# A change to a kernel

A Trainium2 kernel in raw Bass. Each change is traced through the code before it is run; then its result is given, and at the end why.

## The inputs

From the reference program:

~~~python
kernel_name = 'mk_audio_tower_d1_tok_audfeat512_r4_2a58a2'
~~~

The reference program's inputs, by name, type and shape:

~~~text
x: float32 [128, 750, 32]
L0_tok_W: float32 [512, 128]
L0_tok_b: float32 [128]
L0_attn_Wq: float32 [8, 128, 64]
L0_attn_Wk: float32 [8, 128, 64]
L0_attn_Wv: float32 [8, 128, 128]
L0_attn_Wlt: float32 [1024, 128]
L0_ffn_Wr: float32 [128, 8]
L0_ffn_br: float32 [8]
L0_ffn_W1: float32 [8, 128, 512]
L0_ffn_b1: float32 [8, 512]
L0_ffn_W2: float32 [8, 512, 128]
L0_ffn_b2: float32 [8, 128]
~~~

## The kernel

This version passes the check below. Parts that the changes do not touch are left out, as marked.

~~~python
from contextlib import ExitStack
import concourse.bass as bass
from concourse import mybir
ALU = mybir.AluOpType
ACT = mybir.ActivationFunctionType
F32 = mybir.dt.float32
F32R = mybir.dt.float32r
I32 = mybir.dt.int32
AX_X = mybir.AxisListType.X
P = 128
B, L, FEAT = 128, 750, 32
PATCH, STRIDE = 16, 8
S = (L - PATCH) // STRIDE + 1
D = 128
H, E = 8, 64
NE, FF = 8, 512
FC = FF // P
EPS = 1e-5
T = B * S
ROW = STRIDE * FEAT
NROW = S + 1
KC = ROW // P
GB = 4
NG = B // GB
GT = GB * S
HH = H // 2
UN = 2 * GB
LAG_T, LAG_M, LAG_V = 2, 3, 7
CT = 512
NCH = T // CT
RT = CT // P
NT = T // P
AC = H * D // P
# ... lines 34 to 39 left out
RING = 8
LAG_H, LAG_R, LAG_Y = 1, 2, 3
# ... lines 42 to 44 left out
def at_least(eng, sem, value):
    if isinstance(value, int) and value <= 0:
        return
    eng.wait_ge(sem, value)
def back(g, k, lag):
    k -= lag
    while k < 0:
        g, k = g - 1, k + UN
    return g, k
def exists(g):
    return not isinstance(g, int) or 0 <= g < NG
def build(nc, x, tok_w, tok_b, wq, wk, wv, wlt, wr, br, w1, b1, w2, b2, out):
# ... lines 57 to 63 left out
    with ExitStack() as ctx, nc.allow_non_contiguous_dma("biases once"):
        def sb(name, shape, dt=F32, stack=ctx):
            return stack.enter_context(nc.sbuf_tensor(name, shape, dt))
        def sem(name):
            return ctx.enter_context(nc.semaphore(name))
        ident = sb("ident", [P, P])
        center = sb("center", [P, P])
        average = sb("average", [P, P])
        ones = sb("ones", [P, P])
        before = sb("before", [P, P])
        wlt_h = sb("wlt_h", [P, AC, D], F32R)
# ... lines 75 to 80 stand in the diff
        before_r = sb("before_r", [P, P], F32R)
        ones_r = sb("ones_r", [P, P], F32R)
        power = sb("power", [P, GB])
# ... lines 84 to 95 stand in the diff
        xT = sb("xT", [P, KC, GB, NROW], stack=first)
        hT = sb("hT", [D, GT], stack=first)
        sqA = sb("sqA", [D, GT], stack=first)
        hcA = sb("hcA", [D, GT], stack=first)
        varA = sb("varA", [S, GB], stack=first)
        rstdA = sb("rstdA", [S, GB], stack=first)
        diag = sb("diag", [S, GB, S], stack=first)
# ... lines 103 to 109 stand in the diff
        expo = sb("expo", [S, 2, HH, S], stack=first)
# ... lines 111 to 120 stand in the diff
        padi = sb("padi", [1, NE], I32)
        whosei = sb("whosei", [1, TILES + 12], I32)
# ... lines 123 to 130 stand in the diff
        sqB = sb("sqB", [D, CT], stack=second)
        hcB = sb("hcB", [D, CT], stack=second)
        varB = sb("varB", [P, RT], stack=second)
        rstdB = sb("rstdB", [P, 2, RT], stack=second)
        lg = sb("lg", [P, RT, NE], stack=second)
        eq = sb("eq", [P, RT, NE], stack=second)
        key = sb("key", [P, RT, NE], stack=second)
        one1 = sb("one1", [P, RT, NE], stack=second)
        one2 = sb("one2", [P, RT, NE], stack=second)
        mask = sb("mask", [P, RT, NE], F32R, stack=second)
        place = sb("place", [P, RT, NE], stack=second)
        top = sb("top", [P, 8, RT], stack=second)
# ... lines 143 to 171 left out
        bank = [ctx.enter_context(nc.psum_tensor(f"bank{i}", [P, 512], F32)) for i in range(8)]
        front_ps, score_ps, probT_ps, mix_ps, val_ps = bank[0:2], bank[2:4], bank[4:6], bank[6], bank[7]
        turn_ps, proj_ps, tok_ps, res_ps, count_ps, hc_ps, var_ps = bank[0:2], bank[2], bank[3], bank[4], bank[5], bank[6], bank[7]
        xt_ps, hid_ps, back_ps, y_ps = bank[0], bank[1:3], bank[3:5], bank[5:7]
        ws_small, ws_tok, ws_qk, ws_v, ws_lt, ws_1, ws_2 = (sem(n) for n in (
            "ws_small", "ws_tok", "ws_qk", "ws_v", "ws_lt", "ws_1", "ws_2"))
        cs = sem("cs")
        qkT_done, qkT_kept, pair_done, pair_kept = (sem(n) for n in ("qkT_done", "qkT_kept", "pair_done", "pair_kept"))
        split_lt, split_12, split_b2, b2_moved = (sem(n) for n in ("split_lt", "split_12", "split_b2", "b2_moved"))
        x_in = [sem("x_in0"), sem("x_in1")]
# ... lines 182 to 194 stand in the diff
            "aT_done", "aTh_kept", "aTl_kept", "proj_done", "h1_kept"))
        hc2_done, sq2_kept, hcs2_kept, var2_done, var2_kept, rstd2_kept = (sem(n) for n in (
            "hc2_done", "sq2_kept", "hcs2_kept", "var2_done", "var2_kept", "rstd2_kept"))
        lg_done, route, mask_kept, gap_kept, gapexp_kept, count_done, posi_kept = (sem(n) for n in (
            "lg_done", "route", "mask_kept", "gap_kept", "gapexp_kept", "count_done", "posi_kept"))
        tok_done, trow1_kept, trow2_kept, res_done, res_kept, goal_kept = (sem(n) for n in (
            "tok_done", "trow1_kept", "trow2_kept", "res_done", "res_kept", "goal_kept"))
        scattered = [sem("scattered0"), sem("scattered1")]
        passed = sem("passed")
        table, pads_in, b1_in = sem("table"), sem("pads_in"), sem("b1_in")
        tile_in = [sem(f"tile_in{i}") for i in range(RING)]
        xt_done, xh_kept, xl_kept, goal_read = (sem(n) for n in ("xt_done", "xh_kept", "xl_kept", "goal_read"))
        hid_done, pre_kept, back_done, hidh_kept, hidl_kept, y_done, y_kept = (sem(n) for n in (
            "hid_done", "pre_kept", "back_done", "hidh_kept", "hidl_kept", "y_done", "y_kept"))
        y_out = [sem(f"y_out{i}") for i in range(4)]
# ... lines 210 to 215 stand in the diff
            mm(dst, wh, vh, start=start, stop=False)
            mm(dst, wh, vl, start=False, stop=False)
            return mm(dst, wl, vh, start=False, stop=stop)
# ... lines 219 to 252 left out
        def tile_experts(eng, i):
            sl = slice(RING * i, RING * i + 12) if isinstance(i, int) else bass.ds(RING * i, 12)
# ... lines 255 to 264 left out
        def first_part_over(eng):
            eng.wait_ge(h_out, 16 * NG)
            for half in (0, 1):
                eng.wait_ge(val_out[half], 16 * NG)
        @block.sync
        def _(sp):
# ... lines 271 to 277 stand in the diff
                    src = x_rows[g * GB:(g + 1) * GB, 0:NROW * ROW]
                else:
                    src = x_rows[bass.ds(g * GB, GB), 0:NROW * ROW]
                sp.dma_start(xin[:, q], src.rearrange("b (r c) -> r b c", c=ROW)).then_inc(x_in[q], 16)
            def store_h(g):
                at_least(sp, h_kept, g + 1)
                dst = h_dram[:, g * GT:(g + 1) * GT] if isinstance(g, int) else h_dram[:, bass.ds(g * GT, GT)]
                sp.dma_start(dst, hT[:]).then_inc(h_out, 16)
# ... lines 286 to 288 left out
            def step(g, k, i, q):
# ... lines 290 to 294 left out
                gv, h = back(g, k, LAG_V)
                if h % HH == HH - 1 and exists(gv):
                    half = h // HH
                    at_least(sp, val_kept, H * gv + h + 1)
                    dst = ax_in[gv * GB:(gv + 1) * GB] if isinstance(gv, int) else ax_in[bass.ds(gv * GB, GB)]
# ... lines 300 to 306 stand in the diff
                if isinstance(c, int):
# ... lines 308 to 316 stand in the diff
                    load_a(c + 2, i + 1, q)
            steps_second(sp, chunk)
            sp.wait_ge(table, 1)
            sp.dma_start(b1b[:], b1.rearrange("e f -> (e f)").partition_broadcast(P)).then_inc(b1_in, 16)
            sp.wait_ge(pads_in, 16 * (NE + SPARE))
            for half in (0, 1):
                sp.wait_ge(scattered[half], 16 * 2 * RT * ((NCH + 1 - half) // 2))
# ... lines 324 to 331 left out
            def rows(ap, c, first):
                sl = slice(first + c * CT, first + (c + 1) * CT) if isinstance(c, int) else bass.ds(c * CT + first, CT)
# ... lines 334 to 341 left out
        def _(pool):
# ... lines 343 to 357 left out
                                     base=0, pattern=[[-1, P]], channel_multiplier=1))
            const(pool.affine_select(out=before[:], in_=before[:], compare_op=ALU.is_gt, fill=0.0, base=0,
                                     pattern=[[1, P]], channel_multiplier=-1))
            assert count[0] == 9
            for e in range(NE):
# ... lines 363 to 369 stand in the diff
                pool.tensor_tensor(low, src, high.bitcast(F32), ALU.subtract).then_inc(split_12, 1)
            def scale_prob(g, k):
                n = UN * g + k
# ... lines 373 to 375 left out
                nc.gpsimd.tensor_tensor(prob[:, k % 2], expo[:, k % 2],
                                        inv[:, k % 2].unsqueeze(2).to_broadcast([S, HH, S]), ALU.mult).then_inc(prob_kept, 1)
            def root(g):
                at_least(pool, var_kept, g + 1)
                at_least(pool, diag_kept, g)
                nc.gpsimd.tensor_tensor(rstdA[:], varA[:], power[0:S, :], ALU.pow).then_inc(rstd_kept, 1)
            def low_xn(g, q):
                at_least(pool, xnh_kept, g + 1)
                at_least(pool, z_done, H * g)
# ... lines 385 to 391 stand in the diff
                if exists(g):
# ... lines 393 to 418 stand in the diff
                ins.then_inc(goal_kept, 1)
                pool.wait_ge(goal_kept, laid[0])
            lay(pool.iota(base[:], pattern=[[ROOM, NE]], base=0, channel_multiplier=0,
# ... lines 422 to 447 left out
            def scatter(c, q, choice):
                if choice == 0:
                    pool_waits((goal_kept, LAID + 2 * c + 2), (trow1_kept, c + 1), (posi_kept, c + 1))
                else:
                    pool_waits((trow2_kept, c + 1))
                for r in range(RT):
                    pool.indirect_dma_start(
                        out=sorted_dram, out_offset=bass.IndirectOffsetOnAxis(ap=posi[:, q, choice, r:r + 1], axis=0),
# ... lines 456 to 467 stand in the diff
            pool.wait_ge(table, 1)
            for half in (0, 1):
                pool.wait_ge(scattered[half], 16 * 2 * RT * ((NCH + 1 - half) // 2))
# ... lines 471 to 474 left out
            def tile(n, i, q):
# ... lines 476 to 480 left out
                if is_tile(m):
                    qm = (q - LAG_Y - 1) % RING
# ... lines 483 to 488 left out
        def _(act):
            A = nc.scalar.activation
            act.dma_start(tokb[:], tok_b.rearrange("(d o) -> d o", o=1)).then_inc(ws_small, 16)
            act.dma_start(wrs[:], wr).then_inc(ws_small, 16)
            act.dma_start(brs[:], br.partition_broadcast(P)).then_inc(ws_small, 16)
            act.dma_start(b2raw[:], b2.rearrange("(o e) d -> o (e d)", o=1)).then_inc(ws_small, 16)
# ... lines 495 to 502 stand in the diff
                A(xT[:, c], front_ps[c][:, 0:GB * NROW].rearrange("p (b r) -> p b r", b=GB), ACT.Copy).then_inc(xT_kept, 1)
            def keep_h(g):
                at_least(act, h_done, g + 1)
                at_least(act, hc_done, g)
                at_least(act, h_out, 16 * g)
                A(hT[:], front_ps[0][:, 0:GT], ACT.Identity, bias=tokb[:]).then_inc(h_kept, 1)
            def keep_sq(g):
                at_least(act, hc_done, g + 1)
                at_least(act, var_done, g)
                A(sqA[:], front_ps[1][:, 0:GT], ACT.Square).then_inc(sq_kept, 1)
            def keep_hc(g):
                at_least(act, xnT_kept, g)
                A(hcA[:], front_ps[1][:, 0:GT], ACT.Copy).then_inc(hcs_kept, 1)
            def keep_xnh(g, q):
                at_least(act, xnT_kept, g + 1)
# ... lines 518 to 529 stand in the diff
                    for c in range(KC):
                        keep_xT(g + 1, c)
                if k == 1 and more:
                    keep_h(g + 1)
                gv, h = back(g, k, LAG_V)
                if exists(gv):
                    a = H * gv + h
                    half = h // HH
# ... lines 538 to 540 left out
                    A(val[:, half, :, h % HH, :], val_ps[:, 0:GT].rearrange("f (b i) -> f b i", b=GB),
                      ACT.Copy).then_inc(val_kept, 1)
                if exists(g):
                    n = UN * g + k
                    at_least(act, cent_kept, n + 1)
                    at_least(act, prob_kept, n - 1)
                    A(expo[:, k % 2], cent[:, k % 2], ACT.Exp, scale=1.0 / E).then_inc(exp_kept, 1)
                if k == 1 and more:
                    keep_sq(g + 1)
# ... lines 550 to 570 stand in the diff
                m = AC * c + j
                at_least(act, aT_done, m + 1)
                at_least(act, proj_done, m - 1)
                A(aT_h[:, j % 2], turn_ps[j % 2][:], ACT.Copy).then_inc(aTh_kept, 1)
            def keep_sq2(c):
                at_least(act, hc2_done, c + 1)
                at_least(act, var2_done, c)
                A(sqB[:], hc_ps[:], ACT.Square).then_inc(sq2_kept, 1)
# ... lines 579 to 616 left out
            def send(c, i, q):
                at_least(act, sum2_kept, c + 1)
                sl = slice(c * CT, (c + 1) * CT) if isinstance(c, int) else bass.ds(c * CT, CT)
                act.dma_start(out[sl, :].rearrange("(r p) d -> p r d", p=P), osb[:, q]).then_inc(out_sent[q], 16)
            blocks(act, NCH, FIN, send)
            for q in range(FIN):
                act.wait_ge(out_sent[q], 16 * ((NCH - q + FIN - 1) // FIN))
# ... lines 624 to 642 stand in the diff
            for j in range(2):
                dve.wait_ge(pair_done, j + 1)
                src = bank[4 + j][:].rearrange("p (h d) -> p h d", h=4)
                V.tensor_copy(pair_h[:, 4 * j:4 * j + 4], src).then_inc(qkT_kept, 1)
                dve.wait_ge(qkT_kept, 5 + j)
                ins = V.tensor_tensor(pair_l[:, 4 * j:4 * j + 4], src, pair_h[:, 4 * j:4 * j + 4].bitcast(F32),
                                      ALU.subtract)
            ins.then_inc(pair_kept, 1)
# ... lines 651 to 654 left out
            def keep_diag(g):
                at_least(dve, rstd_kept, g + 1)
                at_least(dve, spread_done, g)
                V.tensor_tensor(diag[:], ident[0:S, 0:S].unsqueeze(1).to_broadcast([S, GB, S]),
                                rstdA[:].unsqueeze(2).to_broadcast([S, GB, S]), ALU.mult).then_inc(diag_kept, 1)
            def keep_xnT(g, q):
                at_least(dve, spread_done, g + 1)
# ... lines 662 to 683 stand in the diff
                    sc = score_ps[k % 2][0:S, 0:GT].rearrange("i (h j) -> i h j", h=HH)
                    at_least(dve, score_done, n + 1)
                    V.tensor_reduce(peak[:, k % 2], sc, AX_X, ALU.max).then_inc(peak_kept, 1)
                    at_least(dve, peak_kept, n + 1)
                    at_least(dve, exp_kept, n - 1)
                    V.tensor_tensor(cent[:, k % 2], sc, peak[:, k % 2].unsqueeze(2).to_broadcast([S, HH, S]),
                                    ALU.subtract).then_inc(cent_kept, 1)
                if exists(g + 1):
# ... lines 692 to 706 stand in the diff
                    if k == 3:
                        keep_xnT(g + 1, 1 - q)
            steps_first(dve, step)
            first_part_over(dve)
            def keep_aTl(c, j):
                at_least(dve, aTh_kept, AC * c + j + 1)
                at_least(dve, proj_done, AC * c + j - 1)
                V.tensor_tensor(aT_l[:, j % 2], turn_ps[j % 2][:], aT_h[:, j % 2].bitcast(F32),
                                ALU.subtract).then_inc(aTl_kept, 1)
            def keep_h1(c, i, q):
                at_least(dve, proj_done, AC * (c + 1))
                if isinstance(c, int):
                    dve.wait_ge(a_in[q], 32 * (c // 2 + 1))
# ... lines 720 to 726 stand in the diff
                V.tensor_scalar(varB[:], var_ps[:, 0:RT], EPS, None, ALU.add).then_inc(var2_kept, 1)
            def keep_trow(c, q):
                at_least(dve, tok_done, c + 1)
# ... lines 730 to 732 left out
                V.tensor_tensor(trow[:, q, 0, :, 0:D], tok_ps[:].rearrange("p (r d) -> p r d", r=RT),
                                rstdB[:, q].unsqueeze(2).to_broadcast([P, RT, D]), ALU.mult).then_inc(trow1_kept, 1)
            NR = 23
            step_no = [0]
            wide = lambda a: a.unsqueeze(2).to_broadcast([P, RT, NE])
            def link(c, ins):
# ... lines 739 to 760 stand in the diff
                at_least(dve, gapexp_kept, c + 1)
                link(c, V.tensor_scalar(top[:, 6], top[:, 3], 1.0, None, ALU.add))
                link(c, V.reciprocal(top[:, 7], top[:, 6]))
                link(c, V.tensor_tensor(top[:, 6], top[:, 7], top[:, 3], ALU.mult))
                dst = wtab[:, :, c * RT:(c + 1) * RT] if isinstance(c, int) else wtab[:, :, bass.ds(c * RT, RT)]
                link(c, V.tensor_copy(dst, top[:, 6:8]))
            def rows_of(c, q):
                at_least(dve, count_done, c + 1)
                dve.wait_ge(goal_kept, SETUP)
                link(c, V.tensor_tensor(place[:], count_ps[:, 64:64 + RT * NE].rearrange("p (r e) -> p r e", r=RT),
                                        base[:].unsqueeze(1).to_broadcast([P, RT, NE]), ALU.add))
                link(c, V.tensor_tensor(base[:], count_ps[:, 128:128 + NE], base[:], ALU.add))
                link(c, V.tensor_tensor(one2[:], one2[:], place[:], ALU.mult))
                link(c, V.tensor_reduce(posf[:, 0], one2[:], AX_X, ALU.add))
                link(c, V.tensor_tensor(one1[:], one1[:], place[:], ALU.mult))
                V.tensor_reduce(posf[:, 1], one1[:], AX_X, ALU.add).then_inc(route, 1)
                assert step_no[0] + 1 == NR, step_no
                at_least(dve, scattered[q], 16 * 2 * RT * (c // 2) if isinstance(c, int) else 8 * 2 * RT * (c - q))
                at_least(dve, route, NR * c + NR)
# ... lines 780 to 800 stand in the diff
                ins.then_inc(route, 1)
                dve.wait_ge(route, NR * NCH + done[0])
            then(V.tensor_copy(padi[:], base[0:1, :]))
            then(V.tensor_tensor(held[:], base[0:1, :], ebase[0:1, :], ALU.subtract))
# ... lines 805 to 855 left out
            def total_of(c, i, q):
                at_least(dve, y_in[q], 32 * (i + 1))
                at_least(dve, out_sent[q], 16 * i)
                for choice, kept in ((0, sum1_kept), (1, sum2_kept)):
                    if choice == 1:
                        at_least(dve, sum1_kept, c + 1)
                    for r in range(RT):
# ... lines 863 to 867 left out
                        ins = V.scalar_tensor_tensor(osb[:, q, r], yin[:, q, choice, r], w, res if choice == 0 else osb[:, q, r],
# ... lines 869 to 873 left out
        def _(pe):
            pe.wait_ge(cs, 9)
            pe.wait_ge(ws_qk, 32)
            for j in range(4):
                for m in range(4):
                    o = (4 * j + m) * E
                    ins = nc.tensor.transpose(bank[j][0:E, m * D:(m + 1) * D], raw[:, o:o + E], ident[:])
                ins.then_inc(qkT_done, 1)
            pe.wait_ge(qkT_kept, 4)
            for j in range(2):
                for m in range(4):
                    h = 4 * j + m
                    qT = raw[0:E, 2048 + h * D:2048 + (h + 1) * D]
                    kT = raw[0:E, 2048 + (H + h) * D:2048 + (H + h + 1) * D]
                    ins = mm(bank[4 + j][:, m * D:(m + 1) * D], qT, kT, start=True, stop=True)
# ... lines 889 to 895 stand in the diff
                    at_least(pe, x_in[q], 16 * (i + 1))
                for b in range(GB):
                    ins = nc.tensor.transpose(front_ps[c][:, b * NROW:(b + 1) * NROW],
                                              xin[:, q, b, c * P:(c + 1) * P], ident[0:NROW, 0:NROW])
                ins.then_inc(xT_done, 1)
            def embed(g):
                at_least(pe, xT_kept, KC * (g + 1))
                n = 0
                for late in (0, 1):
                    for c in range(KC):
                        ins = mm(front_ps[0][:, 0:GT], tokw[:, late * KC + c], xT[:, c, :, late:late + S],
# ... lines 907 to 912 left out
            def variance(g):
                at_least(pe, sq_kept, g + 1)
                for b in range(GB):
                    ins = mm(front_ps[0][0:S, b:b + 1], sqA[:, b * S:(b + 1) * S], average[:, 0:1], start=True, stop=True)
# ... lines 917 to 920 left out
            def turn_xn(g, q):
                at_least(pe, xnT_kept, g + 1)
                for b in range(GB):
                    ins = nc.tensor.transpose(front_ps[1][0:S, b * D:(b + 1) * D], xnT[:, q, b * S:(b + 1) * S], ident[:])
                ins.then_inc(xn_done, 1)
            def make_z(g, h):
                if h == 0:
# ... lines 928 to 934 stand in the diff
                      True, True).then_inc(z_done, 1)
            for c in range(KC):
                turn_x(0, c, 0, 0)
# ... lines 938 to 944 left out
            def step(g, k, i, q):
                more = exists(g + 1)
                if exists(g):
                    n = UN * g + k
                    half, b = k // GB, k % GB
# ... lines 950 to 953 left out
                if more:
# ... lines 955 to 960 left out
                    if k == 4:
                        turn_xn(g + 1, 1 - q)
                    for h in {5: (1,), 6: (3,), 7: (6,)}.get(k, ()):
# ... lines 964 to 972 stand in the diff
                    if k == 1:
                        centre(g + 1)
                    if k == 3:
                        spread(g + 1)
                    for h in {4: (0,), 5: (2,), 6: (4, 5), 7: (7,)}.get(k, ()):
                        make_z(g + 1, h)
                gt, kt = back(g, k, LAG_T)
# ... lines 980 to 986 stand in the diff
                gm, km = back(g, k, LAG_M)
# ... lines 988 to 1001 stand in the diff
                m = AC * c + j
                if j == 0:
                    if isinstance(c, int):
                        pe.wait_ge(a_in[q], 32 * (c // 2 + 1))
                    else:
# ... lines 1007 to 1013 stand in the diff
                if j == 0:
                    at_least(pe, h1_kept, c)
                at_least(pe, aTh_kept, m + 1)
                at_least(pe, aTl_kept, m + 1)
                three(proj_ps[:], wlt_h[:, j], wlt_l[:, j], aT_h[:, j % 2], aT_l[:, j % 2],
                      j == 0, j == AC - 1).then_inc(proj_done, 1)
# ... lines 1020 to 1023 left out
            def variance2(c):
                at_least(pe, sq2_kept, c + 1)
                at_least(pe, var2_kept, c)
                for r in range(RT):
                    ins = mm(var_ps[:, r:r + 1], sqB[:, r * P:(r + 1) * P], average[:, 0:1], start=True, stop=True)
                ins.then_inc(var2_done, 1)
            def logits(c):
                at_least(pe, hcs2_kept, c + 1)
                at_least(pe, posi_kept, c)
                for r in range(RT):
                    ins = mm(count_ps[:, r * NE:(r + 1) * NE], hcB[:, r * P:(r + 1) * P], wrs[:], start=True, stop=True)
# ... lines 1035 to 1045 left out
            def count(c):
# ... lines 1047 to 1052 left out
                for r in range(RT):
                    ins = mm(count_ps[:, 128:128 + NE], ones_r[:], mask[:, r], start=r == 0, stop=r == RT - 1)
# ... lines 1055 to 1060 left out
            def chunk(c, i, q, more):
                for j in range(AC + 1):
# ... lines 1063 to 1073 left out
                        project(c + 1, j - 1)
                    if j == 2:
                        turn_res(c, q)
                    if j == 4:
# ... lines 1078 to 1083 stand in the diff
            experts = {}
            def tile(n, i, q):
                if q == 0:
# ... lines 1087 to 1142 left out
~~~

## The check

Each version is built for the chip and then run in the instruction-level simulator with its race detector on. The run must end, and the outputs must be finite and agree with the reference within bounds. A version can fail by a data race, a semaphore race, a deadlock, NaN or inf, wrong values, a read of memory that it has not written, or a refusal by the build. The simulator fills memory that was never written with NaN and refuses most reads of bytes that still belong to an earlier tile. The race detector takes semaphore waits and drains, with what follows from them, as order. Queue order serves between TensorE's matmuls and transposes, except in the row-tile case below; on another engine it does not order a compute instruction's write after an earlier compute instruction's read, whatever the distance. It also counts as data races, when nothing orders them, two engines on one PSUM bank and 32-partition quadrant, reads included; two matmuls from different row tiles of one tiling mode into one bank and quadrant; and two Pool instructions in which different Q7 cores both read or both write the same 16 partitions, the cores being counted from each operand's start partition. A wait on an engine's compute instruction covers its earlier compute instructions. Most reads of SBUF or PSUM bytes last written under another tensor's name are refused, padding included.

## Change 1, to the kernel above

~~~diff
--- before.py
+++ after.py
@@ -75,6 +75,9 @@
         wlt_l = sb("wlt_l", [P, AC, D], F32R)
         w1_h = sb("w1_h", [D, NE * FF], F32R)
         w1_l = sb("w1_l", [D, NE * FF], F32R)
+        loading = ExitStack()
+        w2raw = sb("w2raw", [P, NE * FC, 2, D], stack=loading)
+        loading.close()
         w2s = sb("w2s", [P, NE * FC, 2, D], F32R)
         wrs = sb("wrs", [D, NE])
         brs = sb("brs", [P, NE])
@@ -84,12 +87,16 @@
         ones2 = sb("ones2", [2, P], F32R)
         b2s = sb("b2s", [2, NE * D], F32R)
         rank = sb("rank", [P, RT, NE])
+        arow0 = sb("arow0", [P, RT, H * D])
+        raw = arow0[:].rearrange("p r n -> p (r n)")
+        hch0 = sb("hch0", [D, CT])
         first = ExitStack()
         tokw = sb("tokw", [P, 2 * KC, D], stack=first)
         tokb = sb("tokb", [D, 1], stack=first)
         pair_h = sb("pair_h", [D, H, D], F32R, stack=first)
         pair_l = sb("pair_l", [D, H, D], F32R, stack=first)
-        wvs = sb("wvs", [D, H, D], stack=first)
+        wv_h = sb("wv_h", [D, H, D], F32R, stack=first)
+        wv_l = sb("wv_l", [D, H, D], F32R, stack=first)
         b2raw = sb("b2raw", [1, NE * D], stack=first)
         b2_l = sb("b2_l", [1, NE * D], F32R, stack=first)
         xin = sb("xin", [NROW, 2, GB, ROW], stack=first)
@@ -103,7 +110,8 @@
         xnT = sb("xnT", [D, 2, GT], stack=first)
         xn_h = sb("xn_h", [D, GT], F32R, stack=first)
         xn_l = sb("xn_l", [D, GT], F32R, stack=first)
-        xn = sb("xn", [S, 2, GB, D], stack=first)
+        xtok_h = sb("xtok_h", [S, 2, GB, D], F32R, stack=first)
+        xtok_l = sb("xtok_l", [S, 2, GB, D], F32R, stack=first)
         z = sb("z", [D, 2, GB, H, S], stack=first)
         peak = sb("peak", [S, 2, HH], stack=first)
         cent = sb("cent", [S, 2, HH, S], stack=first)
@@ -111,10 +119,13 @@
         total = sb("total", [S, 2, HH], stack=first)
         inv = sb("inv", [S, 2, HH], stack=first)
         prob = sb("prob", [S, 2, HH, S], stack=first)
-        probT = sb("probT", [S, 2, HH, S], stack=first)
-        mix = sb("mix", [D, H, GB, S], stack=first)
+        probT_h = sb("probT_h", [S, 2, HH, S], F32R, stack=first)
+        probT_l = sb("probT_l", [S, 2, HH, S], F32R, stack=first)
+        mix_room = w2s[:].rearrange("p a h d -> p (a h d)")
+        mix_h, mix_l = (mix_room[:, j * H * GT:(j + 1) * H * GT].rearrange("d (h b i) -> d h b i", h=H, b=GB)
+                        for j in (0, 1))
         val = sb("val", [D, 2, GB, HH, S], stack=first)
-        raw = sb("raw", [P, 4096], stack=first)
+        wv_raw = val[:].rearrange("d a b h i -> d (a b h i)")[:, 0:H * D].rearrange("d (h f) -> d h f", h=H)
         first.close()
         h1tok = sb("h1tok", [P, NT, D])
         wtab = sb("wtab", [P, 2, NT])
@@ -123,8 +134,8 @@
         wherei = sb("wherei", [1, TILES], I32)
         goals = sb("goals", [P, RING], I32)
         second = ExitStack()
-        arow = sb("arow", [P, 2, RT, H * D], stack=second)
-        hch = sb("hch", [D, 2, CT], stack=second)
+        arow = [arow0, sb("arow1", [P, RT, H * D], stack=second)]
+        hch = [hch0, sb("hch1", [D, CT], stack=second)]
         aT_h = sb("aT_h", [P, 2, CT], F32R, stack=second)
         aT_l = sb("aT_l", [P, 2, CT], F32R, stack=second)
         h1 = sb("h1", [D, 2, CT], stack=second)
@@ -182,13 +193,15 @@
         xT_done, xT_kept, h_done, h_kept, h_out = (sem(n) for n in ("xT_done", "xT_kept", "h_done", "h_kept", "h_out"))
         hc_done, sq_kept, hcs_kept, var_done, var_kept, rstd_kept, diag_kept, spread_done = (sem(n) for n in (
             "hc_done", "sq_kept", "hcs_kept", "var_done", "var_kept", "rstd_kept", "diag_kept", "spread_done"))
-        xnT_kept, xnh_kept, xnl_kept, xn_done, xn_kept = (sem(n) for n in (
-            "xnT_kept", "xnh_kept", "xnl_kept", "xn_done", "xn_kept"))
+        xnT_kept, xnh_kept, xnl_kept, xn_done, xtokh_kept, xtokl_kept = (sem(n) for n in (
+            "xnT_kept", "xnh_kept", "xnl_kept", "xn_done", "xtokh_kept", "xtokl_kept"))
         z_done, z_kept = sem("z_done"), sem("z_kept")
         score_done, peak_kept, cent_kept, exp_kept, total_kept, inv_kept = (sem(n) for n in (
             "score_done", "peak_kept", "cent_kept", "exp_kept", "total_kept", "inv_kept"))
-        prob_kept, probT_done, probT_kept = sem("prob_kept"), sem("probT_done"), sem("probT_kept")
-        mix_done, mix_kept, val_done, val_kept = (sem(n) for n in ("mix_done", "mix_kept", "val_done", "val_kept"))
+        prob_kept, probT_done, probTh_kept, probTl_kept = (sem(n) for n in (
+            "prob_kept", "probT_done", "probTh_kept", "probTl_kept"))
+        mix_done, mixh_kept, mixl_kept, val_done, val_kept = (sem(n) for n in (
+            "mix_done", "mixh_kept", "mixl_kept", "val_done", "val_kept"))
         val_out = [sem("val_out0"), sem("val_out1")]
         a_in = [sem("a_in0"), sem("a_in1")]
         aT_done, aTh_kept, aTl_kept, proj_done, h1_kept = (sem(n) for n in (
@@ -210,6 +223,7 @@
         y_in = [sem(f"y_in{i}") for i in range(FIN)]
         sum1_kept, sum2_kept = sem("sum1_kept"), sem("sum2_kept")
         out_sent = [sem(f"out_sent{i}") for i in range(FIN)]
+        Z_AT = {4: (0,), 5: (1, 2), 6: (3, 4, 5), 7: (6, 7)}
         block = ctx.enter_context(nc.Block())
         mm = nc.tensor.matmul
         def three(dst, wh, wl, vh, vl, start, stop):
@@ -271,7 +285,7 @@
             sp.dma_start(tokw[:], tok_w.rearrange("(c p) d -> p c d", p=P)).then_inc(ws_tok, 16)
             sp.dma_start(raw[:, 0:H * E], wq.rearrange("h d e -> d h e")).then_inc(ws_qk, 16)
             sp.dma_start(raw[:, H * E:2 * H * E], wk.rearrange("h d e -> d h e")).then_inc(ws_qk, 16)
-            sp.dma_start(wvs[:], wv.rearrange("h d f -> d h f")).then_inc(ws_v, 16)
+            sp.dma_start(wv_raw, wv.rearrange("h d f -> d h f")).then_inc(ws_v, 16)
             def load_x(g, i, q):
                 at_least(sp, xT_done, KC * (g - 1))
                 if isinstance(g, int):
@@ -300,7 +314,6 @@
                     sp.dma_start(dst[:, :, half * HH:(half + 1) * HH, :].rearrange("b f h i -> f b (h i)"),
                                  val[:, half].rearrange("f b h i -> f b (h i)")).then_inc(val_out[half], 16)
             steps_first(sp, step)
-            first_part_over(sp)
             def load_a(c, i, q):
                 at_least(sp, aT_done, AC * (c - 1))
                 at_least(sp, h1_kept, c - 1)
@@ -308,9 +321,13 @@
                     rows, cols = ax_rows[c * CT:(c + 1) * CT, :], h_dram[:, c * CT:(c + 1) * CT]
                 else:
                     rows, cols = ax_rows[bass.ds(c * CT, CT), :], h_dram[:, bass.ds(c * CT, CT)]
-                sp.dma_start(arow[:, q], rows.rearrange("(r p) n -> p r n", p=P)).then_inc(a_in[q], 16)
-                sp.dma_start(hch[:, q], cols).then_inc(a_in[q], 16)
+                sp.dma_start(arow[q][:], rows.rearrange("(r p) n -> p r n", p=P)).then_inc(a_in[q], 16)
+                sp.dma_start(hch[q][:], cols).then_inc(a_in[q], 16)
+            sp.wait_ge(split_12, 8)
+            for half in (0, 1):
+                sp.wait_ge(val_out[half], 16 * (CT // GT + 1))
             load_a(0, 0, 0)
+            first_part_over(sp)
             load_a(1, 0, 1)
             def chunk(c, i, q, more):
                 if not isinstance(c, int) or c + 2 < NCH:
@@ -363,7 +380,7 @@
                 const(pool.memset(rank[:, :, e:e + 1], float(NE - e)))
             pool.wait_ge(pair_kept, 1)
             pool.wait_ge(split_lt, 2)
-            pool.dma_start(raw[:], w1.rearrange("e d f -> d e f")).then_inc(ws_1, 16)
+            pool.dma_start(raw, w1.rearrange("e d f -> d e f")).then_inc(ws_1, 16)
             def split(src, high, low, n):
                 pool.tensor_copy(high, src).then_inc(split_12, 1)
                 pool.wait_ge(split_12, n)
@@ -385,7 +402,6 @@
                 nc.gpsimd.tensor_tensor(xn_l[:], xnT[:, q], xn_h[:].bitcast(F32), ALU.subtract).then_inc(xnl_kept, 1)
             root(0)
             low_xn(0, 0)
-            state = {"w": 0}
             def step(g, k, i, q):
                 if k == 2 and exists(g + 1):
                     root(g + 1)
@@ -393,26 +409,15 @@
                     scale_prob(g, k)
                 if k == 3 and exists(g + 1):
                     low_xn(g + 1, 1 - q)
-                if isinstance(g, int) and g in (0, 1) and k in (1, 3, 5, 7):
+                if isinstance(g, int) and g == 0 and k in (1, 3, 5, 7):
                     j = (k - 1) // 2
                     sl = slice(j * 1024, (j + 1) * 1024)
-                    src = raw[:, sl]
-                    if g == 0:
-                        if k == 1:
-                            pool.wait_ge(ws_1, 16)
-                        hi, lo = w1_h[:, sl], w1_l[:, sl]
-                    else:
-                        if k == 1:
-                            pool.wait_ge(ws_2, 16)
-                        hi, lo = w2s[:, 8 * j:8 * j + 8, 0], w2s[:, 8 * j:8 * j + 8, 1]
-                        src = src.rearrange("p (a d) -> p a d", d=D)
-                    state["w"] += 2
-                    split(src, hi, lo, state["w"] - 1)
-                    if g == 0 and k == 7:
-                        pool.wait_ge(split_12, state["w"])
-                        pool.dma_start(raw[:], w2.rearrange("e (c p) d -> p (e c) d", p=P)).then_inc(ws_2, 16)
+                    if k == 1:
+                        pool.wait_ge(ws_1, 16)
+                    split(raw[:, sl], w1_h[:, sl], w1_l[:, sl], 2 * j + 1)
             steps_first(pool, step)
             first_part_over(pool)
+            pool.dma_start(w2raw[:, :, 1], w2.rearrange("e (c p) d -> p (e c) d", p=P)).then_inc(ws_2, 16)
             laid = [0]
             def lay(ins):
                 laid[0] += 1
@@ -456,12 +461,17 @@
                         in_=trow[:, q, choice, r], in_offset=None).then_inc(scattered[q], 16)
             def chunk(c, i, q, more):
                 after_first = not isinstance(c, int) or c > 0
-                if after_first:
-                    scatter(c - 1, 1 - q, 0)
                 root2(c, q)
                 if after_first:
-                    scatter(c - 1, 1 - q, 1)
+                    for choice in (0, 1):
+                        scatter(c - 1, 1 - q, choice)
                 set_goals(c, q)
+                if isinstance(c, int) and c in (1, 2):
+                    if c == 1:
+                        pool.wait_ge(ws_2, 16)
+                    for j in (2 * c - 2, 2 * c - 1):
+                        a = slice(8 * j, 8 * j + 8)
+                        split(w2raw[:, a, 1], w2s[:, a, 0], w2s[:, a, 1], 8 + 2 * j + 1)
             steps_second(pool, chunk)
             for choice in (0, 1):
                 scatter(NCH - 1, (NCH - 1) % 2, choice)
@@ -495,8 +505,6 @@
             act.dma_start(raw[:, 2 * H * E:2 * H * E + AC * D], wlt.rearrange("(c p) d -> p c d", p=P)).then_inc(ws_lt, 16)
             act.wait_ge(ws_small, 4 * 16)
             act.wait_ge(cs, 9)
-            act.wait_ge(split_b2, 2)
-            act.dma_start(b2s[1:2, :].bitcast(F32), b2_l[:].bitcast(F32)).then_inc(b2_moved, 16)
             def keep_xT(g, c):
                 at_least(act, xT_done, KC * g + c + 1)
                 at_least(act, h_done, g)
@@ -518,12 +526,26 @@
                 at_least(act, z_done, H * g)
                 at_least(act, xnl_kept, g)
                 A(xn_h[:], xnT[:, q], ACT.Copy).then_inc(xnh_kept, 1)
+            def keep_xtokh(g, q):
+                at_least(act, xn_done, g + 1)
+                at_least(act, mix_done, UN * (g - 1))
+                A(xtok_h[:, q], front_ps[1][0:S, :].rearrange("t (b d) -> t b d", b=GB), ACT.Copy).then_inc(xtokh_kept, 1)
+            def keep_z(g, h, q):
+                at_least(act, z_done, H * g + h + 1)
+                at_least(act, score_done, UN * (g - 1))
+                A(z[:, q, :, h, :], front_ps[h % 2][:, 0:GT].rearrange("d (b j) -> d b j", b=GB),
+                  ACT.Copy).then_inc(z_kept, 1)
             for c in range(KC):
                 keep_xT(0, c)
             keep_h(0)
             keep_sq(0)
             keep_hc(0)
             keep_xnh(0, 0)
+            keep_xtokh(0, 0)
+            for h in range(H):
+                keep_z(0, h, 0)
+            act.wait_ge(split_b2, 2)
+            act.dma_start(b2s[1:2, :].bitcast(F32), b2_l[:].bitcast(F32)).then_inc(b2_moved, 16)
             def step(g, k, i, q):
                 more = exists(g + 1)
                 if k == 0 and more:
@@ -550,21 +572,26 @@
                     keep_hc(g + 1)
                 if k == 3 and more:
                     keep_xnh(g + 1, 1 - q)
+                if k == 4 and more:
+                    keep_xtokh(g + 1, 1 - q)
+                if more:
+                    for h in Z_AT.get(k, ()):
+                        keep_z(g + 1, h, 1 - q)
                 gt, kt = back(g, k, LAG_T)
                 if exists(gt):
                     n = UN * gt + kt
                     at_least(act, probT_done, n + 1)
                     at_least(act, mix_done, n - 1)
-                    A(probT[:, kt % 2], probT_ps[kt % 2][0:S, 0:GT].rearrange("j (h i) -> j h i", h=HH),
-                      ACT.Copy).then_inc(probT_kept, 1)
+                    A(probT_h[:, kt % 2], probT_ps[kt % 2][0:S, 0:GT].rearrange("j (h i) -> j h i", h=HH),
+                      ACT.Copy).then_inc(probTh_kept, 1)
                 gm, km = back(g, k, LAG_M)
                 if exists(gm):
                     n = UN * gm + km
                     half, b = km // GB, km % GB
                     at_least(act, mix_done, n + 1)
                     at_least(act, val_done, H * gm + HH * half - HH)
-                    A(mix[:, half * HH:(half + 1) * HH, b, :],
-                      mix_ps[:, 0:GT].rearrange("d (h i) -> d h i", h=HH), ACT.Copy).then_inc(mix_kept, 1)
+                    A(mix_h[:, half * HH:(half + 1) * HH, b, :],
+                      mix_ps[:, 0:GT].rearrange("d (h i) -> d h i", h=HH), ACT.Copy).then_inc(mixh_kept, 1)
             steps_first(act, step)
             first_part_over(act)
             def keep_aTh(c, j):
@@ -624,19 +651,7 @@
         @block.vector
         def _(dve):
             V = nc.vector
-            dve.wait_ge(ws_small, 4 * 16)
-            V.tensor_copy(b2s[0:1, :], b2raw[:]).then_inc(split_b2, 1)
-            dve.wait_ge(split_b2, 1)
-            V.tensor_tensor(b2_l[:], b2raw[:], b2s[0:1, :].bitcast(F32), ALU.subtract).then_inc(split_b2, 1)
             dve.wait_ge(cs, 9)
-            V.tensor_copy(ones2[:], ones[0:2, :]).then_inc(split_b2, 1)
-            V.tensor_copy(ones_r[:], ones[:]).then_inc(split_b2, 1)
-            V.tensor_copy(before_r[:], before[:]).then_inc(split_b2, 1)
-            dve.wait_ge(ws_lt, 16)
-            lt = raw[:, 2 * H * E:2 * H * E + AC * D].rearrange("p (c d) -> p c d", c=AC)
-            V.tensor_copy(wlt_h[:], lt).then_inc(split_lt, 1)
-            dve.wait_ge(split_lt, 1)
-            V.tensor_tensor(wlt_l[:], lt, wlt_h[:].bitcast(F32), ALU.subtract).then_inc(split_lt, 1)
             for j in range(4):
                 dve.wait_ge(qkT_done, j + 1)
                 V.tensor_copy(raw[0:E, 2048 + 512 * j:2048 + 512 * (j + 1)], bank[j][0:E, :]).then_inc(qkT_kept, 1)
@@ -662,22 +677,31 @@
                 at_least(dve, hcs_kept, g + 1)
                 at_least(dve, score_done, UN * (g - 1))
                 V.tensor_tensor(xnT[:, q], front_ps[0][:, 0:GT], hcA[:], ALU.mult).then_inc(xnT_kept, 1)
-            def keep_xn(g, q):
-                at_least(dve, xn_done, g + 1)
+            def keep_xtokl(g, q):
+                at_least(dve, xtokh_kept, g + 1)
                 at_least(dve, mix_done, UN * (g - 1))
-                V.tensor_copy(xn[:, q], front_ps[1][0:S, :].rearrange("t (b d) -> t b d", b=GB)).then_inc(xn_kept, 1)
-            def keep_z(g, h, q):
-                at_least(dve, z_done, H * g + h + 1)
-                at_least(dve, score_done, UN * (g - 1))
-                V.tensor_copy(z[:, q, :, h, :],
-                              front_ps[h % 2][:, 0:GT].rearrange("d (b j) -> d b j", b=GB)).then_inc(z_kept, 1)
+                V.tensor_tensor(xtok_l[:, q], front_ps[1][0:S, :].rearrange("t (b d) -> t b d", b=GB),
+                                xtok_h[:, q].bitcast(F32), ALU.subtract).then_inc(xtokl_kept, 1)
             keep_var(0)
             keep_diag(0)
             keep_xnT(0, 0)
-            keep_xn(0, 0)
-            for h in range(H):
-                keep_z(0, h, 0)
-            Z_AT = {4: (0,), 5: (1, 2), 6: (3, 4, 5), 7: (6, 7)}
+            keep_xtokl(0, 0)
+            dve.wait_ge(ws_small, 4 * 16)
+            V.tensor_copy(b2s[0:1, :], b2raw[:]).then_inc(split_b2, 1)
+            dve.wait_ge(split_b2, 1)
+            V.tensor_tensor(b2_l[:], b2raw[:], b2s[0:1, :].bitcast(F32), ALU.subtract).then_inc(split_b2, 1)
+            V.tensor_copy(ones2[:], ones[0:2, :]).then_inc(split_b2, 1)
+            V.tensor_copy(ones_r[:], ones[:]).then_inc(split_b2, 1)
+            V.tensor_copy(before_r[:], before[:]).then_inc(split_b2, 1)
+            dve.wait_ge(ws_lt, 16)
+            lt = raw[:, 2 * H * E:2 * H * E + AC * D].rearrange("p (c d) -> p c d", c=AC)
+            V.tensor_copy(wlt_h[:], lt).then_inc(split_lt, 1)
+            dve.wait_ge(split_lt, 1)
+            V.tensor_tensor(wlt_l[:], lt, wlt_h[:].bitcast(F32), ALU.subtract).then_inc(split_lt, 1)
+            dve.wait_ge(ws_v, 16)
+            V.tensor_copy(wv_h[:], wv_raw).then_inc(split_lt, 1)
+            dve.wait_ge(split_lt, 3)
+            V.tensor_tensor(wv_l[:], wv_raw, wv_h[:].bitcast(F32), ALU.subtract).then_inc(split_lt, 1)
             def step(g, k, i, q):
                 if exists(g):
                     n = UN * g + k
@@ -692,15 +716,28 @@
                     if k == 2:
                         keep_var(g + 1)
                     if k == 4:
-                        keep_xn(g + 1, 1 - q)
-                    for h in Z_AT.get(k, ()):
-                        keep_z(g + 1, h, 1 - q)
+                        keep_xtokl(g + 1, 1 - q)
                 if exists(g):
                     at_least(dve, exp_kept, n + 1)
                     V.tensor_reduce(total[:, k % 2], expo[:, k % 2], AX_X, ALU.add).then_inc(total_kept, 1)
                     at_least(dve, total_kept, n + 1)
                     at_least(dve, prob_kept, n - 1)
                     V.reciprocal(inv[:, k % 2], total[:, k % 2]).then_inc(inv_kept, 1)
+                gt, kt = back(g, k, LAG_T)
+                if exists(gt):
+                    n = UN * gt + kt
+                    at_least(dve, probTh_kept, n + 1)
+                    V.tensor_tensor(probT_l[:, kt % 2], probT_ps[kt % 2][0:S, 0:GT].rearrange("j (h i) -> j h i", h=HH),
+                                    probT_h[:, kt % 2].bitcast(F32), ALU.subtract).then_inc(probTl_kept, 1)
+                gm, km = back(g, k, LAG_M)
+                if exists(gm):
+                    n = UN * gm + km
+                    half, b = km // GB, km % GB
+                    at_least(dve, mixh_kept, n + 1)
+                    V.tensor_tensor(mix_l[:, half * HH:(half + 1) * HH, b, :],
+                                    mix_ps[:, 0:GT].rearrange("d (h i) -> d h i", h=HH),
+                                    mix_h[:, half * HH:(half + 1) * HH, b, :].bitcast(F32),
+                                    ALU.subtract).then_inc(mixl_kept, 1)
                 if exists(g + 1):
                     if k == 2:
                         keep_diag(g + 1)
@@ -720,7 +757,7 @@
                 else:
                     dve.wait_ge(a_in[q], 16 * (c - q + 2))
                 at_least(dve, res_done, c - 1)
-                V.tensor_tensor(h1[:, q], proj_ps[:], hch[:, q], ALU.add).then_inc(h1_kept, 1)
+                V.tensor_tensor(h1[:, q], proj_ps[:], hch[q][:], ALU.add).then_inc(h1_kept, 1)
             def keep_var2(c):
                 at_least(dve, var2_done, c + 1)
                 at_least(dve, rstd2_kept, c)
@@ -739,22 +776,24 @@
                 step_no[0] += 1
                 ins.then_inc(route, 1)
                 dve.wait_ge(route, NR * c + step_no[0])
-            def choose(c, q):
+            def take_logits(c, q):
                 step_no[0] = 0
                 at_least(dve, lg_done, c + 1)
-                at_least(dve, count_done, c)
                 at_least(dve, rstd2_kept, c + 1)
                 link(c, V.tensor_tensor(lg[:], count_ps[:, 0:RT * NE].rearrange("p (r e) -> p r e", r=RT),
                                         wide(rstdB[:, q]), ALU.mult))
                 link(c, V.tensor_tensor(lg[:], lg[:], brs[:].unsqueeze(1).to_broadcast([P, RT, NE]), ALU.add))
-                for which, one, m, kk in ((0, one1, top[:, 0], top[:, 4]), (1, one2, top[:, 1], top[:, 5])):
-                    link(c, V.tensor_reduce(m, lg[:], AX_X, ALU.max))
-                    link(c, V.tensor_tensor(eq[:], lg[:], wide(m), ALU.is_equal))
-                    link(c, V.tensor_tensor(key[:], eq[:], rank[:], ALU.mult))
-                    link(c, V.tensor_reduce(kk, key[:], AX_X, ALU.max))
-                    link(c, V.tensor_tensor(one[:], rank[:], wide(kk), ALU.is_equal))
-                    if which == 0:
-                        link(c, V.scalar_tensor_tensor(lg[:], one[:], -3.0e38, lg[:], ALU.mult, ALU.add))
+            def largest(c, which, one):
+                m, kk = top[:, which], top[:, 4 + which]
+                link(c, V.tensor_reduce(m, lg[:], AX_X, ALU.max))
+                link(c, V.tensor_tensor(eq[:], lg[:], wide(m), ALU.is_equal))
+                link(c, V.tensor_tensor(key[:], eq[:], rank[:], ALU.mult))
+                link(c, V.tensor_reduce(kk, key[:], AX_X, ALU.max))
+                link(c, V.tensor_tensor(one[:], rank[:], wide(kk), ALU.is_equal))
+            def second_largest(c):
+                link(c, V.scalar_tensor_tensor(lg[:], one1[:], -3.0e38, lg[:], ALU.mult, ALU.add))
+                largest(c, 1, one2)
+                at_least(dve, count_done, c)
                 V.tensor_tensor(mask[:], one1[:], one2[:], ALU.add).then_inc(mask_kept, 1)
                 V.tensor_tensor(top[:, 2], top[:, 1], top[:, 0], ALU.subtract).then_inc(gap_kept, 1)
             def weigh(c):
@@ -780,21 +819,29 @@
                 V.tensor_copy(posi[:, q], posf[:]).then_inc(posi_kept, 1)
             for j in range(AC):
                 keep_aTl(0, j)
+            WEIGHED = 17
             def chunk(c, i, q, more):
                 keep_h1(c, i, q)
                 for j in range(AC):
                     if more:
                         keep_aTl(c + 1, j)
+                    if j == 1 and (not isinstance(c, int) or c > 0):
+                        step_no[0] = WEIGHED
+                        rows_of(c - 1, 1 - q)
                     if j == 3:
                         keep_var2(c)
                     if j == 4:
-                        choose(c, q)
+                        take_logits(c, q)
+                        largest(c, 0, one1)
                     if j == 5:
+                        second_largest(c)
                         keep_trow(c, q)
                     if j == 7:
                         weigh(c)
-                rows_of(c, q)
+                        assert step_no[0] == WEIGHED, step_no
             steps_second(dve, chunk)
+            step_no[0] = WEIGHED
+            rows_of(NCH - 1, (NCH - 1) % 2)
             done = [0]
             def then(ins):
                 done[0] += 1
@@ -889,7 +936,6 @@
                 ins.then_inc(pair_done, 1)
             pe.wait_ge(pair_kept, 1)
             pe.wait_ge(ws_tok, 16)
-            pe.wait_ge(ws_v, 16)
             def turn_x(g, c, i, q):
                 at_least(pe, z_kept, H * g)
                 if c == 0:
@@ -928,7 +974,7 @@
                     at_least(pe, xnh_kept, g + 1)
                     at_least(pe, xnl_kept, g + 1)
                 if h == 1:
-                    at_least(pe, xn_kept, g + 1)
+                    at_least(pe, xtokl_kept, g + 1)
                 if h >= 2:
                     at_least(pe, z_kept, H * g + h - 1)
                 three(front_ps[h % 2][:, 0:GT], pair_h[:, h], pair_l[:, h], xn_h[:], xn_l[:],
@@ -964,9 +1010,9 @@
                         make_z(g + 1, h)
                 gv, h = back(g, k, LAG_V)
                 if exists(gv):
-                    at_least(pe, mix_kept, UN * gv + (h // HH + 1) * GB)
+                    at_least(pe, mixl_kept, UN * gv + (h // HH + 1) * GB)
                     at_least(pe, val_kept, H * gv + h)
-                    mm(val_ps[:, 0:GT], wvs[:, h], mix[:, h], start=True, stop=True).then_inc(val_done, 1)
+                    three(val_ps[:, 0:GT], wv_h[:, h], wv_l[:, h], mix_h[:, h], mix_l[:, h], True, True).then_inc(val_done, 1)
                 if more:
                     if k == 0:
                         turn_x(g + 1, 1, i + q, 1 - q)
@@ -980,7 +1026,7 @@
                 if exists(gt):
                     n = UN * gt + kt
                     at_least(pe, prob_kept, n + 1)
-                    at_least(pe, probT_kept, n - 1)
+                    at_least(pe, probTl_kept, n - 1)
                     for m in range(HH):
                         ins = nc.tensor.transpose(probT_ps[kt % 2][0:S, m * S:(m + 1) * S], prob[:, kt % 2, m], ident[0:S, 0:S])
                     ins.then_inc(probT_done, 1)
@@ -988,14 +1034,15 @@
                 if exists(gm):
                     n = UN * gm + km
                     qm = q if k >= LAG_M else 1 - q
-                    at_least(pe, probT_kept, n + 1)
-                    at_least(pe, xn_kept, gm + 1)
-                    at_least(pe, mix_kept, n)
-                    mm(mix_ps[:, 0:GT], xn[:, qm, km % GB], probT[:, km % 2], start=True, stop=True).then_inc(mix_done, 1)
+                    at_least(pe, probTl_kept, n + 1)
+                    at_least(pe, xtokl_kept, gm + 1)
+                    at_least(pe, mixl_kept, n)
+                    three(mix_ps[:, 0:GT], xtok_h[:, qm, km % GB], xtok_l[:, qm, km % GB],
+                          probT_h[:, km % 2], probT_l[:, km % 2], True, True).then_inc(mix_done, 1)
+            pe.wait_ge(split_lt, 4)
             steps_first(pe, step)
             first_part_over(pe)
             pe.wait_ge(split_lt, 2)
-            pe.wait_ge(split_12, 16)
             pe.wait_ge(split_b2, 5)
             pe.wait_ge(b2_moved, 16)
             def turn_a(c, j, q):
@@ -1007,7 +1054,7 @@
                         pe.wait_ge(a_in[q], 16 * (c - q + 2))
                 at_least(pe, aTl_kept, m - 1)
                 for r in range(RT):
-                    ins = nc.tensor.transpose(turn_ps[j % 2][:, r * P:(r + 1) * P], arow[:, q, r, j * P:(j + 1) * P], ident[:])
+                    ins = nc.tensor.transpose(turn_ps[j % 2][:, r * P:(r + 1) * P], arow[q][:, r, j * P:(j + 1) * P], ident[:])
                 ins.then_inc(aT_done, 1)
             def project(c, j):
                 m = AC * c + j
@@ -1078,6 +1125,7 @@
                         turn_tok(c)
             steps_second(pe, chunk)
             pe.wait_ge(table, 1)
+            pe.wait_ge(split_12, 16)
             pe.wait_ge(posi_kept, NCH)
             pe.wait_ge(trow1_kept, NCH)
             pe.wait_ge(res_kept, NCH)
~~~

### Trace

1. The diff by hunk.
 - `w2raw` opens and closes before `w2s`, so the two share bytes.
 - `arow0`, with its view `raw`, and `hch0` move to the outer stack. `wvs` becomes `wv_h`/`wv_l`.
 - `xn` becomes `xtok_h`/`xtok_l`, and `probT` becomes `probT_h`/`probT_l`. `mix` becomes two views of `w2s`, and `wv_raw` becomes a view of `val`.
 - `arow` and `hch` become lists. The semaphores `xtokh_kept`, `xtokl_kept`, `probTh_kept`, `probTl_kept`, `mixh_kept` and `mixl_kept` replace three old ones. `Z_AT` moves.
 - SP: `wv` lands in `wv_raw`; `load_a(0, 0, 0)` is issued before `first_part_over`, after two new waits.
 - Pool: only w1 is split in group 0; w2 is loaded after the first part and split in chunks 1 and 2; the scatters move after `root2`.
 - Activation: the b2 move goes later; it gains `keep_xtokh`, `keep_z` and the high halves.
 - Vector: the b2, ones and wlt splits move from the top to after `keep_xtokl(0, 0)`, and a wv split is added. Low halves are added to the step. `choose` is divided, and `rows_of` runs one chunk late.
 - TensorE: three-term matmuls for val and mix, a wait `split_lt` 4 before the steps, and `split_12` 16 moved to after `steps_second`.

2. Space, in bytes per partition, with S = 92, GT = 368.
 Outer before `first`: the five square constants 2560, wlt 8192, w1 32768, w2s 32768, wrs and brs 64, `before_r`, `ones_r` and `power` 1040, `ones2` 512, b2s 4096, rank 128, arow0 16384, hch0 2048. Sum 100560.
 First: tokw and tokb 2052, pair 8192, wv 8192, b2raw and b2_l 8192, xin 8192, xT 2976, hT/sqA/hcA 4416, varA and rstdA 32, diag 1472, xnT 2944, xn_h/l 2944, xtok 8192, z 23552, peak/total/inv 96, cent/expo/prob 8832, probT 5888, val 11776. Sum 107940.
 Together 208500, against about 208 KiB usable by the Trainium skill's SBUF page. It fits by about 4 KiB. In the second part 18432 bytes only change stack, so that total stays.

3. Is the `w2raw`/`w2s` sharing a refused read? The DMA writes `w2raw[:, :, 1]` under that name, and `split` reads `w2raw[:, a, 1]` under the same name. It writes `w2s[:, a, 0]`, reads that back as `w2s`, then overwrites `w2s[:, a, 1]` in place. The mix views need 2 × 2944 = 5888 of 8192 elements and are written as `w2s` before use. The names agree.

4. Does `load_a(0, 0, 0)` overwrite `raw` too early? SP waits `split_12` 8. Pool's four splits of two increments each reach 8 when w1's last low half is written. Pool loads w1 only after `pair_kept` 1 and `split_lt` 2, so earlier readers of `raw` are finished by then.
 Is h_dram complete for columns 0 to 511? They come from groups 0 and 1. SP has already passed `at_least(sp, h_kept, g + 1)` for later groups, and `keep_h(g)` waits `h_out` 16·g, so those two stores have landed.

5. The moved block on Vector. Which instructions waited on it, and where do they stand? The removed lines held the first two increments of `split_lt`: `V.tensor_copy(wlt_h[:], lt).then_inc(split_lt, 1)` and the `wlt_l` subtraction. They now follow `keep_var(0)`, `keep_diag(0)`, `keep_xnT(0, 0)` and `keep_xtokl(0, 0)`. The waiters on `split_lt` outside Vector are Pool's `pool.wait_ge(split_lt, 2)`, which is an unchanged line, TensorE's new 4 and its old 2.

6. Following Vector from the start: `cs` 9 is met by Pool's constants. `qkT_done` is met by the transposes, then `pair_done`, and Vector raises `pair_kept` to 1. `keep_var(0)` depends on TensorE and Activation: the x transposes, embed, centre, square and variance of group 0. Those need ws_tok, x, tokb and the pair; nothing printed there needs `split_lt`, as TensorE's wait of 4 stands after the group 0 work, just before `steps_first`. Activation's b2 wait has moved after `keep_z`, so it does not stop `keep_xT(0, c)`.
 `keep_diag(0)` begins with `at_least(dve, rstd_kept, g + 1)`, that is `rstd_kept` ≥ 1.

7. Who raises `rstd_kept`? Only `root(g)` on Pool: `nc.gpsimd.tensor_tensor(rstdA[:], varA[:], power[0:S, :], ALU.pow).then_inc(rstd_kept, 1)`. Its first call, `root(0)`, stands after the definitions of `split`, `scale_prob` and `low_xn`, hence in Pool's stream after
 `pool.wait_ge(pair_kept, 1)`, `pool.wait_ge(split_lt, 2)` and `pool.dma_start(raw, w1...)`.
 Pool therefore passes the first wait and stops at `split_lt` ≥ 2 with the value 0.

8. Can anything else release it? All four increments of `split_lt` are in the Vector block after `keep_xtokl(0, 0)`. Vector stands at `rstd_kept` ≥ 1 with the value 0. Each engine runs its own instruction stream, and neither wait can be passed over. Pool waits for Vector's wlt split, and Vector waits for Pool's `root(0)`. The cycle closes with no data or timing choice in it. In the old order Vector split wlt before any wait on Pool's `root(0)`, so `split_lt` reached 2 independently.

9. What does the rest do meanwhile? Even with `keep_diag(0)` passed, `keep_xtokl(0, 0)` needs `xtokh_kept`, which comes from `xn_done`, which needs `xnT_kept` from Vector after spread, itself fed by `diag_kept`. All of it lies behind the same stop. TensorE then waits in spread, and Activation in `keep_xnh(0, 0)`.

10. Do races come before the stop? The wv load into `val` is followed by the wv split on Vector, and TensorE's `split_lt` 4 precedes the steps that lead to the first val write. The other early accesses keep their waits. `WEIGHED` = 17 counts 2 + 5 + 6 + 4 links: 2 in `take_logits`, 5 in the first `largest`, 1 + 5 in `second_largest`, and 4 printed links in `weigh`, where `top[:, 6]`, the reciprocal, the product and the copy are that 4. The remaining 6 up to NR = 23 are five links in `rows_of` and its last reduce, so the assertions hold and the build goes on.

11. Weighing: space fits, the aliases agree in name, and the early load is ordered. One fault is certain on every schedule: Pool at `split_lt` ≥ 2 and Vector at `rstd_kept` ≥ 1 wait for each other during the prologue, before any output is written. The forecast is a deadlock.

Verdict before the run: it deadlocks (chance of passing: 2 in 100).

### Result

The version deadlocked.

~~~text
DeadlockException: Deadlock detected!
simulate(): machine quiescent with 28 timeline(s) still parked — deadlock:
  core 0 I-1647: parked on SemWait { wait: SyncWait { sync_type: semaphore, id: 131, ant_name: Some("xnT_kept"), wait_mode: sem_ge_imm, wait_value: Some(1), wait_reg: None }, receive_overhead_ns: 8 }
  core 0 I-3057: parked on SemWait { wait: SyncWait { sync_type: semaphore, id: 128, ant_name: Some("rstd_kept"), wait_mode: sem_ge_imm, wait_value: Some(1), wait_reg: None }, receive_overhead_ns: 7 }
[cut]
~~~

## Trying a fix

Steps 7 and 8 found it: the message's `rstd_kept` at 1 is Vector's wait in `keep_diag(0)`, and `xnT_kept` at 1 waits behind it; the rest is cut. Pool must reach `root(0)` and `low_xn(0, 0)` before its `split_lt` wait; moving Pool's w1 load keeps Vector's new order.

~~~diff
--- before.py
+++ after.py
@@ -379,7 +379,4 @@
             for e in range(NE):
                 const(pool.memset(rank[:, :, e:e + 1], float(NE - e)))
-            pool.wait_ge(pair_kept, 1)
-            pool.wait_ge(split_lt, 2)
-            pool.dma_start(raw, w1.rearrange("e d f -> d e f")).then_inc(ws_1, 16)
             def split(src, high, low, n):
                 pool.tensor_copy(high, src).then_inc(split_12, 1)
@@ -403,4 +400,7 @@
             root(0)
             low_xn(0, 0)
+            pool.wait_ge(pair_kept, 1)
+            pool.wait_ge(split_lt, 2)
+            pool.dma_start(raw, w1.rearrange("e d f -> d e f")).then_inc(ws_1, 16)
             def step(g, k, i, q):
                 if k == 2 and exists(g + 1):
~~~

Pool now raises `rstd_kept` and `xnl_kept` with no need of `split_lt`, so Vector passes `keep_xtokl(0, 0)` and raises `split_lt` to 4. The w1 load still follows both waits and precedes the first `ws_1` wait, so `raw` stays protected and no count or space changes. The remaining risk is a fault the deadlock hid, such as the late `rows_of` or w2 splits that depend on left-out loop lines; the printed waits there appear consistent. Chance of passing: 80 in 100.

The patched version deadlocked.

~~~text
DeadlockException: Deadlock detected!
simulate(): machine quiescent with 15 timeline(s) still parked — deadlock:
  Core 0: ACT waits for DVE, DVE waits for ACT.
  The program has branches, so an instruction said to be still to come may never run.
  Core 0: ACT is stuck at I-1697 (EventSemaphore, just before kernel.py:528): xnT_kept (Sem131) is 1 and must be >= 2. DVE I-3128 (TensorTensor, kernel.py:679) would add 1, but comes 3 instructions after I-3123, where DVE is stuck; 4 more instructions would add to it.
  Core 0: DVE is stuck at I-3123 (TensorTensor, kernel.py:730): probTh_kept (Sem147) is 1 and must be >= 2. ACT I-1700 (Activation, kernel.py:585) would add 1, but comes 2 instructions after I-1697, where ACT is stuck; 46 more instructions would add to it.
  Core 0: SP is stuck at I-67 (DMACopy, kernel.py:314): val_kept (Sem153) is 0 and must be >= 4. ACT I-1742 (Activation, kernel.py:5
~~~

### A second try, on top of the first

The first fault is gone: the prologue passes, and a cycle it hid shows in step k = 3 of group 0. ACT is at `xnT_kept` ≥ 2, the wait of `keep_xnh(1, ...)`, which precedes its `probT_h` copy. DVE is at `probTh_kept` ≥ 2: with `LAG_T` 2, k = 3 gives n = 1. It waits in the new `probT_l` block, which stands before `keep_xnT(1, ...)`, the increment that ACT needs. SP's `val_kept` wait follows from that; its line is cut. Change 1 put the low halves ahead of Vector's closing `keep_diag` and `keep_xnT`. Vector must run those two first, as Activation does its own normalisation before `probT_h`. Placing them after `inv` mends every group, and the same order at k = 2.

~~~diff
--- before.py
+++ after.py
@@ -724,4 +724,9 @@
                     at_least(dve, prob_kept, n - 1)
                     V.reciprocal(inv[:, k % 2], total[:, k % 2]).then_inc(inv_kept, 1)
+                if exists(g + 1):
+                    if k == 2:
+                        keep_diag(g + 1)
+                    if k == 3:
+                        keep_xnT(g + 1, 1 - q)
                 gt, kt = back(g, k, LAG_T)
                 if exists(gt):
@@ -739,9 +744,4 @@
                                     mix_h[:, half * HH:(half + 1) * HH, b, :].bitcast(F32),
                                     ALU.subtract).then_inc(mixl_kept, 1)
-                if exists(g + 1):
-                    if k == 2:
-                        keep_diag(g + 1)
-                    if k == 3:
-                        keep_xnT(g + 1, 1 - q)
             steps_first(dve, step)
             first_part_over(dve)
~~~

At k = 3 TensorE's `spread` precedes its probability transposes and needs only `diag_kept` and mix halves from earlier steps, so Vector raises `xnT_kept`, Activation passes `keep_xnh` and then raises `probTh_kept`. At k = 2 Pool's `root` comes before its scaling, so `keep_diag` is free too. The moved calls keep all their waits, and space is unchanged. The second part has not yet run; a fault in the late `rows_of` or the w2 splits could still show. Chance of passing: 77 in 100.

The patched version passed the check.

The run confirms both cycles gone, simulated only, not on a chip; neither move of the last patch ran alone. It cures the fault and keeps the change, but at k = 3 `probT_l` and `mix_l` now follow the spread wait. "Vector must run those two first" is false: of the two calls only `keep_xnT` is in the cycle. By the printed lines, moving Activation's `keep_xnh` behind both of its high-half copies would break the cycle too. "needs only `diag_kept`" and the first try's "must" for `low_xn(0, 0)` guess at left-out lines.

## Why change 1 failed

The deciding rule comes from the code: each stream passes its waits in order, so an increment behind a wait cannot release what that wait depends on. In the kernel before, Vector split wlt at the top of its stream, before any wait on Pool's `root(0)`. Inside the step, nothing on Vector waited for Activation's probability copy. The Trainium skill's hang-debugging page lists unsatisfiable semaphore waits as a cause of hangs, so a chip would hang as well.

The trace in hindsight. Steps 5 to 8 decided it, and the first try's run, which got past the prologue, bears them out.

Step 11 is right that the fault it names is certain on every schedule, but the trace missed a second one, which the first try's run showed. The wait on `probTh_kept` that the change added to Vector's step forms a cycle with `keep_xnh` at k = 3; step 10 looked only for races and link counts there. The patched version has neither cycle.

Step 9's "TensorE then waits in spread" rests on left-out lines, and it leaves out SP: the load for group 2 needs only `xT_done` at 2, which group 0's x transposes reach, and SP stops after it in `store_h(1)` on `h_kept`. The byte sums 100560, 107940 and 208500 and the link counts 17 and 23 recount correctly.

To carry over. When a change moves a block that increments a semaphore later in one engine's stream, list every waiter and check what each waiter's engine must still issue for the moved block to be reached. Do the same for each wait added inside a repeated step, against the order of the other engine's step.
